# A change to a kernel

A Trainium2 kernel in raw Bass. Each change is traced through the code before it is run; then its result is given, and at the end why.

## The inputs

The reference program's inputs, by name, type and shape:

~~~text
L0_attn_x: bfloat16 [2, 1024, 256]
L0_attn_W_qkv: bfloat16 [256, 768]
L0_attn_b_qkv: bfloat16 [768]
L0_attn_W_out: bfloat16 [256, 256]
L0_attn_b_out: bfloat16 [256]
L0_ffn_router_w: float32 [16, 256]
L0_ffn_expert_bias: float32 [16]
L0_ffn_gate_proj: float32 [16, 256, 224]
L0_ffn_up_proj: float32 [16, 256, 224]
L0_ffn_down_proj: float32 [16, 224, 256]
L1_attn_Wq: float32 [256, 256]
L1_attn_Wk: float32 [256, 256]
L1_attn_Wv: float32 [256, 256]
L1_attn_Wf: float32 [32, 256]
L1_attn_bf: float32 [32]
L1_attn_Wo: float32 [256, 256]
L1_ffn_w_gate: int8 [256, 1024]
L1_ffn_w_up: int8 [256, 1024]
L1_ffn_w_down: int8 [1024, 256]
L1_ffn_s_gate: float32 [1024]
L1_ffn_s_up: float32 [1024]
L1_ffn_s_down: float32 [256]
~~~

## The kernel

This version passes the check below. Parts that the changes do not touch are left out, as marked.

~~~python
from contextlib import ExitStack
import concourse.bass as bass
from concourse import mybir
ALU = mybir.AluOpType
ACT = mybir.ActivationFunctionType
F32 = mybir.dt.float32
BF16 = mybir.dt.bfloat16
I8 = mybir.dt.int8
I32 = mybir.dt.int32
P = 128
B = 2
S = 1024
D = 256
T = B * S // P
TB = S // P
KC = D // P
EPS = 1e-5
E = 16
# ... lines 19 to 26 left out
MASKED = -1e30
class Core:
# ... lines 29 to 32 left out
    def sb(self, name, shape, dt):
        return self.ctx.enter_context(self.nc.sbuf_tensor(f"{self.tag}_{name}", shape, dt))
    def ps(self, name, shape, dt):
        return self.ctx.enter_context(self.nc.psum_tensor(f"{self.tag}_{name}", shape, dt))
    def sem(self, name):
        s = Core.semaphores.enter_context(self.nc.semaphore(f"{self.tag}_{name}"))
        Core.counted.append(s)
        return s
def clear(nc):
    with nc.Block() as block:
        @block.gpsimd
        def _(pool):
            for s in Core.counted:
# ... lines 46 to 52 stand in the diff
        block = ctx.enter_context(nc.Block())
# ... lines 54 to 61 stand in the diff
            act.dma_start(mask[:], a["mask"]).then_inc(loaded, 16)
            act.wait_ge(ident_loaded, 16)
            nc.scalar.copy(ident_b[:], ident_f[:]).then_inc(rounded, 1)
            act.wait_ge(rounded, 1)
class Norm:
# ... lines 67 to 81 left out
    def signals(self):
        self.counted, self.chain, self.std_ready, self.less_done, self.normed, self.half_set = (
            self.c.sem(n) for n in ("counted", "chain", "std_ready", "less_done", "normed", "half_set"))
# ... lines 85 to 124 left out
def normalise(nc, tag, x, xT=None, ident=None, dt=None, res=None, out=None):
    with ExitStack() as ctx:
        c = Core(nc, ctx, tag)
        added = c.sem("added")
        if res is not None:
            x_in, y, first = res
# ... lines 131 to 137 left out
        if out is not None:
            stored = c.sem("stored")
        block = ctx.enter_context(nc.Block())
        @block.gpsimd
        def _(pool):
            if res is not None:
                first.root(pool)
            if xT is not None:
                second.root(pool)
        @block.vector
        def _(dve):
            if res is not None:
# ... lines 150 to 154 left out
                for t in range(T + 1):
                    if t < T:
                        if first.rounded:
                            first.tile(dve, t, y[:, t, :], yn[:, t, :])
# ... lines 159 to 175 left out
            def _(pe):
                for g in range(T // per):
                    pe.wait_ge(second.normed, per * (g + 1))
                    if g >= 2:
                        pe.wait_ge(copied, g - 1)
                    for k in range(KC):
                        for i in range(per):
                            last = nc.tensor.transpose(turned[:, g % 2, k, i, :],
                                                       xn[:, per * g + i, k * P:(k + 1) * P], ident[:])
                    last.then_inc(turn_done, 1)
        @block.scalar
        def _(act):
            if res is not None and not first.rounded:
                for t in range(T):
                    first.tile_on_act(act, t, y[:, t, :], yn[:, t, :])
            if xT is not None:
                for g in range(T // per):
                    act.wait_ge(turn_done, g + 1)
                    nc.scalar.copy(xT[:, :, g * per * P:(g + 1) * per * P],
                                   turned[:, g % 2].rearrange("p k i n -> p k (i n)")).then_inc(copied, 1)
                act.wait_ge(copied, T // per)
        if out is not None:
            @block.sync
            def _(sp):
                o = out.rearrange("b (t p) d -> p (b t) d", p=P)
                for g in range(NG):
# ... lines 202 to 208 stand in the diff
        w_sb = c.sb("w", [P, KC, 3 * D], BF16)
        b_sb = c.sb("b", [P, 2 * KC], BF16)
        bq = c.sb("bq", [P, 2 * KC], F32)
        bv_sb = c.sb("bv", [P, D], BF16)
        qk = c.sb("qk", [P, 2 * KC, B * S], BF16)
        raw = c.sb("raw", [P, 4, 512], BF16)
# ... lines 215 to 222 stand in the diff
            sp.dma_start(w_sb[:], w.rearrange("(k p) n -> p k n", p=P)).then_inc(loaded, 16)
            sp.dma_start(b_sb[:], b[0:2 * D].rearrange("(c p) -> p c", p=P), allow_slow_non_contiguous=True).then_inc(loaded, 16)
            sp.dma_start(bv_sb[:], bv[0:1, :].broadcast_to([P, D])).then_inc(loaded, 16)
            for ch in range(2 * KC):
                rows = (q_rows if ch < KC else k_rows)
                for s in range(B):
                    sp.wait_ge(qk_ready, 4 * ch + 2 * s + 2)
                    sp.dma_start(rows[s * D + (ch % KC) * P:s * D + (ch % KC + 1) * P, :],
                                 qk[:, ch, s * S:(s + 1) * S]).then_inc(stored, 16)
            sp.wait_ge(stored, 16 * 2 * KC * B)
        @block.tensor
        def _(pe):
            pe.wait_ge(loaded, 48)
            for ch in range(2 * KC):
                for n in range(4):
                    i = 4 * ch + n
                    if i >= 4:
                        pe.wait_ge(raw_ready, i - 3)
                    for k in range(KC):
                        last = nc.tensor.matmul(acc[:, i % 4, :], w_sb[:, k, ch * P:(ch + 1) * P],
                                                xT[:, k, n * 512:(n + 1) * 512], start=(k == 0), stop=(k == KC - 1))
                    last.then_inc(acc_ready, 1)
            for t in range(T):
                if t >= 2:
                    pe.wait_ge(vraw_ready, t - 1)
                for k in range(KC):
# ... lines 249 to 254 stand in the diff
                act.wait_ge(acc_ready, i + 1)
                if i >= 4:
                    act.wait_ge(qk_ready, i - 3)
                nc.scalar.mul(raw[:, i % 4, :], acc[:, i % 4, :], 0.25 if i // 4 < KC else 1.0).then_inc(raw_ready, 1)
            for t in range(T):
                act.wait_ge(v_acc, t + 1)
                if t >= 2:
                    act.wait_ge(v_ready, t - 1)
                nc.scalar.copy(vraw[:, t % 2, :], vacc[:, t % 2, 0:D]).then_inc(vraw_ready, 1)
        @block.vector
        def _(dve):
            dve.wait_ge(loaded, 48)
            nc.vector.tensor_scalar(bq[:, 0:KC], b_sb[:, 0:KC], 0.25, None, ALU.mult).then_inc(bias_ready, 1)
            nc.vector.tensor_copy(bq[:, KC:2 * KC], b_sb[:, KC:2 * KC]).then_inc(bias_ready, 1)
            dve.wait_ge(bias_ready, 2)
            for i in range(8 * KC):
                ch = i // 4
                dve.wait_ge(raw_ready, i + 1)
                nc.vector.tensor_scalar(qk[:, ch, (i % 4) * 512:(i % 4 + 1) * 512], raw[:, i % 4, :], bq[:, ch:ch + 1],
                                        None, ALU.add).then_inc(qk_ready, 1)
            for t in range(T):
                dve.wait_ge(vraw_ready, t + 1)
# ... lines 277 to 282 left out
RING = 4
PR = 12
AHEAD = 3
HW = 32
# ... lines 287 to 291 left out
        for qb, h in ((e // 2, e % 2), (e // 2 + TB // 2, 1 - e % 2)):
# ... lines 293 to 295 left out
CHUNKS = row_chunks()
# ... lines 297 to 300 left out
def exp_steps():
    steps = []
    for half in range(2):
        for kb in range(4 * half + 4):
            q0 = max(kb, 4 * half) * P
            for h in range(2):
                steps.append((h, kb, q0, (half + 1) * 512 - q0, kb >= 4 * half))
    return steps
# ... lines 309 to 314 stand in the diff
        for h in range(2):
            out.append((qb, h, at))
            at += (qb + 1) * P
    return out, at
# ... lines 319 to 329 stand in the diff
        turned_sb = c.sb("turned_sb", [P, 4, S], BF16)
        mx = c.sb("mx", [P, 2, NI], BF16)
        total = c.sb("total", [P, 2, NI], F32)
# ... lines 333 to 337 left out
        names = ("sc_ready", "maxed", "less_max", "exp_done", "summed", "inv_ready", "p_ready", "turn_done", "pv_done", "o_free", "v_ready", "mark")
        (sc_ready, maxed, less_max, exp_done, summed, inv_ready, p_ready, turn_done, pv_done, o_free,
         v_ready, mark) = (c.sem(n) for n in names)
        copied = (c.sem("copied_even"), c.sem("copied_odd"))
        qk_loaded = (c.sem("qk_loaded0"), c.sem("qk_loaded1"))
        block = ctx.enter_context(nc.Block())
        main = units // 2 - 1
        def rounds(eng, slot):
            with eng.Fori(0, main, 1) as r:
                slot(r, 0, False)
                slot(r, 1, False)
            slot(main, 0, False)
            slot(main, 1, True)
        def after(r, j):
            return (r, 1) if j == 0 else (r + 1, 0)
        def copy_turned(eng, copy, r, j, e):
# ... lines 354 to 356 left out
            eng.wait_ge(pv_done, 2 * NI * r + n + 1)
            copy(turned_sb[:, e % 4, 0:w], turned[:, e % 2, 0:w]).then_inc(copied[e % 2], 1)
        @block.sync
        def _(sp):
            def load(r, j):
# ... lines 362 to 368 stand in the diff
                for j in range(2):
                    sp.wait_ge(sc_ready, 2 * NI * r + NI * (j + 1))
                    load(r + 1, j)
        @block.tensor
        def _(pe):
            pe.sem_inc(turn_done, 2 * NI)
            pe.sem_inc(pv_done, 4)
            def scores(r, j, e):
                qb, h, _ = ITEMS[e]
                n = NI * j + e
                if e == 0:
                    pe.wait_ge(qk_loaded[j], 64 * (r + 1))
                pe.wait_ge(maxed, 2 * NI * r + n + 1)
# ... lines 382 to 389 stand in the diff
                n = NI * j + e
                pe.wait_ge(p_ready, 2 * NI * r + n + 1)
                pe.wait_ge(copied[e % 2], NI * r + n // 2 + 1)
                for kb in range(qb + 1):
                    last = nc.tensor.transpose(turned[:, n % 2, kb * P:(kb + 1) * P],
                                               rows[:, j, at + kb * P:at + (kb + 1) * P], ident_b[:])
                last.then_inc(turn_done, 1)
            def values(r, j, e):
                qb, h, _ = ITEMS[e]
                n = NI * j + e
                if e == 0:
                    pe.wait_ge(v_ready, 2 * r + j + 1)
# ... lines 402 to 407 left out
                last.then_inc(pv_done, 1)
            for e in range(NI):
                scores(0, 0, e)
            def slot(r, j, last):
                for e in range(NI + 4):
                    if not last and e < NI:
                        scores(*after(r, j), e)
                    if 2 <= e < NI + 2:
                        turn(r, j, e - 2)
                    if e >= 4:
                        values(r, j, e - 4)
            rounds(pe, slot)
        @block.scalar
        def _(act):
            act.sem_inc(summed, 2)
            act.sem_inc(o_free, 2)
            def exp(r, j, e):
                qb, h, at = ITEMS[e]
# ... lines 426 to 428 left out
            def total_of(r, j, e):
                qb, h, at = ITEMS[e]
# ... lines 431 to 439 left out
            def slot(r, j, last):
                for e in range(NI + 2):
                    if not last and 1 <= e <= NI:
                        total_of(*after(r, j), e - 1)
                    if e - 2 in ACT_TURNED:
                        copy_turned(act, nc.scalar.copy, r, j, e - 2)
                    if not last and e < NI:
                        exp(*after(r, j), e)
                finish(r, j)
# ... lines 449 to 455 left out
        def _(pool):
            def copy_v(r, j):
                nc.gpsimd.tensor_copy(v_sb[:, j], v_units[:, 2 * r + j]).then_inc(v_ready, 1)
            copy_v(0, 0)
            def slot(r, j, last):
                if not last:
                    pool.wait_ge(pv_done, 2 * NI * r + NI * j + 4)
                    pool.sem_inc(mark)
                    copy_v(*after(r, j))
            rounds(pool, slot)
        @block.vector
        def _(dve):
# ... lines 468 to 470 left out
            def maximum(r, j, e):
                qb, h, at = ITEMS[e]
# ... lines 473 to 481 left out
            def less(r, j, e):
                qb, h, at = ITEMS[e]
# ... lines 484 to 493 left out
            def scale(r, j, e):
                qb, h, at = ITEMS[e]
# ... lines 496 to 500 left out
            def slot(r, j, last):
                for e in range(NI + 2):
# ... lines 503 to 512 left out
                        less(*after(r, j), e)
                    if e == 1:
                        inverse(r, j)
# ... lines 516 to 522 stand in the diff
        v_sb = c.sb("v", [P, RING, TB, 2, HW], dt)
        oT = c.sb("oT", [2 * HW, 2, S], F32)
        odd = c.sb("odd", [2 * HW, 2, S], F32)
        probs = c.sb("probs", [P, PR, 512], dt)
        unread = c.sb("unread", [P, SLOTS, 512], BF16)
        mx = c.sb("mx", [P, 2, 2, TB, 2], F32)
        mcol = c.sb("mcol", [P, 2, TB, 2, 64], BF16)
        row = c.ps("row", [P, SLOTS, 512], F32)
# ... lines 531 to 539 stand in the diff
        block = ctx.enter_context(nc.Block())
        main = units // RING - 1
        def rounds(eng, slot):
            with eng.Fori(0, main, 1) as g:
                for j in range(RING):
                    slot(g, j, 2)
            for j in range(RING):
                slot(main, j, min(2, RING - 1 - j))
# ... lines 548 to 550 left out
        def _(sp):
            def load(u, j):
                k_load(sp, u, k_sb[:, j], qk_loaded[j])
                q_load(sp, u, q_sb[:, j], qk_loaded[j])
            def store(u, j, g):
                sp.wait_ge(added, RING * g + j + 1)
                for h in range(2):
                    sp.dma_start(o_rows[bass.ds((u * 2 + h) * (hd + 1), hd + 1), :],
                                 oT[HW * h:HW * h + hd + 1, j % 2]).then_inc(stored[j % 2], 16)
            for k in range(2):
                sp.sem_inc(stored[k], STORED)
            for j in range(3):
                load(j, j)
            def slot(g, j, left):
                if type(g) is not int or j + 3 < RING:
                    sp.wait_ge(st_ready, NS * RING * g + NS * j + 2)
                    load(RING * g + (j + 3), (j + 3) % RING)
                store(RING * g + j, j, g)
            rounds(sp, slot)
            for k in range(2):
                sp.wait_ge(stored[k], STORED * (units // 2 + 1))
        @block.tensor
        def _(pe):
            pe.sem_inc(pv_done, PR)
            def row_chunk(g, j, i):
                qb, h, lo, w = CHUNKS[i]
                if i == 0:
                    pe.wait_ge(qk_loaded[j], 16 * loads * (g + 1))
                if i == SLOTS - 1 and (j or type(g) is not int or g):
                    pe.wait_ge(max_added, RING * g + j)
                pe.wait_ge(row_free, NC * RING * g + NC * j + i + 1)
                nc.tensor.matmul(row[:, i % SLOTS, 0:w], q_sb[:, j, qb * P:(qb + 1) * P],
                                 k_sb[:, j, h, lo:lo + w], start=True, stop=True).then_inc(row_ready, 1)
            def turn_max(g, j):
                pe.wait_ge(m_parts, 3 * RING * g + 3 * j + 3)
                pe.wait_ge(row_free, NC * RING * g + NC * (j + 1) + SLOTS)
                turned_bank = row[:, SLOTS - 1].bitcast(BF16)
                for qb in range(TB):
                    last = nc.tensor.transpose(turned_bank[:, qb * P:(qb + 1) * P],
                                               mcol[:, j % 2, qb].rearrange("p h r -> p (h r)"), ident_b[:])
                last.then_inc(turned, 1)
            def scores(g, j, s):
                h, kb, q0, w, diag = STEPS[s]
                n = NS * j + s
# ... lines 595 to 606 stand in the diff
                    pe.wait_ge(v_ready, RING * g + j + 1)
# ... lines 608 to 613 stand in the diff
                    at = HW * (2 * (kb % 2) + h)
                    last = nc.tensor.matmul(o[at:at + HW, half, q:q + w], v_sb[:, j, kb, h, :],
                                            probs[:, (NS * j + s) % PR, 0:w], start=(kb < 2), stop=(kb >= 4 * half + 2),
                                            skip_group_check=True)
                last.then_inc(pv_done, 4)
            def later(g, j, left, what):
                for i in what:
                    if i == TURN:
                        if left:
                            turn_max(*after(g, j, 1))
                    elif i >= NC // 2:
                        if left:
                            row_chunk(*after(g, j, 1), i)
                    elif left > 1:
                        row_chunk(*after(g, j, 2), i)
            for i in range(NC):
                row_chunk(0, 0, i)
            for i in range(SLOTS - 1):
                row_chunk(0, 1, i)
            turn_max(0, 0)
            for i in range(SLOTS - 1, NC // 2):
                row_chunk(0, 1, i)
            for s in range(AHEAD):
                scores(0, 0, s)
            def slot(g, j, left):
                for four in range(NS // 4):
                    for i in range(4):
                        s = 4 * four + i + AHEAD
                        if s < NS:
                            scores(g, j, s)
# ... lines 644 to 650 stand in the diff
            act.sem_inc(exp_done, AHEAD)
            act.sem_inc(o_free[0], 1)
            act.wait_ge(o_clear, 1)
            def copy_first(g, j):
                act.wait_ge(pv_done, NS * RING * g + NS * j + FIRST_HALF + PR)
                act.wait_ge(stored[j % 2], STORED * (RING // 2) * g + STORED * (j // 2 + 1))
                nc.scalar.copy(oT[:, j % 2, 0:512], o[0:2 * HW, 0, :])
                nc.scalar.copy(odd[:, j % 2, P:512], o[2 * HW:4 * HW, 0, P:512]).then_inc(o_free[0], 1)
            def copy_second(g, j):
                act.wait_ge(pv_done, NS * RING * g + NS * j + PR)
                nc.scalar.copy(oT[:, (j + 1) % 2, 512:S], o[0:2 * HW, 1])
                nc.scalar.copy(odd[:, (j + 1) % 2, 512:S], o[2 * HW:4 * HW, 1]).then_inc(o_free[1], 1)
            def slot(g, j, left):
                for s in range(NS):
                    h, kb, q0, w, _ = STEPS[s]
                    n = NS * j + s
                    act.wait_ge(st_ready, NS * RING * g + n + 1)
                    act.wait_ge(pv_done, NS * RING * g + NS * j + 4 * (s // 4 + 1))
                    nc.scalar.activation(probs[:, n % PR, 0:w], st[:, n % AHEAD, 0:w], ACT.Exp).then_inc(exp_done, 1)
                    if s == 3:
                        copy_second(g, j)
                    if s == 12:
                        copy_first(g, j)
# ... lines 674 to 676 left out
        def _(pool):
            def copy_v(u, j):
                nc.gpsimd.tensor_copy(v_sb[:, j % RING, :, :, 0:hd + 1], v_units[:, u]).then_inc(v_ready, 1)
            def add_odd(g, j):
                pool.wait_ge(o_free[1], RING * g + j + 2)
                pool.sem_inc(mark)
                to = oT[0:2 * HW, j % 2, P:S]
                nc.gpsimd.tensor_tensor(out=to, in0=to, in1=odd[:, j % 2, P:S], op=ALU.add).then_inc(added, 1)
# ... lines 685 to 697 stand in the diff
            nc.vector.memset(o[:, 1], 0.0).then_inc(o_clear, 1)
            nc.vector.memset(mcol[:], 0.0).then_inc(m_clear, 1)
            dve.wait_ge(m_clear, 1)
            def max_of(g, j, i):
                qb, h, lo, w = CHUNKS[i]
                at = S - (qb + 1) * P + lo
                dve.wait_ge(row_ready, NC * RING * g + NC * j + i + 1)
                dve.wait_ge(row_free, NC * RING * g + NC * j + i + 1)
                dve.sem_inc(mark)
                nc.vector.tensor_tensor_reduce(
                    out=unread[:, i % SLOTS, 0:w], in0=row[:, i % SLOTS, 0:w], in1=mask[:, at:at + w], scale=1.0,
                    scalar=-3e38, op0=ALU.add, op1=ALU.max,
                    accum_out=mx[:, j % 2, lo // 512, qb, h:h + 1]).then_inc(row_free, 1)
            def parts_of_max(g, j):
                m, top = mcol[:, j % 2], mx[:, j % 2, 0]
                n = 3 * RING * g + 3 * j
                dve.wait_ge(row_free, NC * RING * g + NC * (j + 1) + SLOTS)
# ... lines 715 to 717 left out
                nc.vector.tensor_scalar(m[:, :, :, m_row], top, -1.0, None, ALU.mult).then_inc(m_parts, 1)
                dve.wait_ge(m_parts, n + 2)
                nc.vector.scalar_tensor_tensor(out=m[:, :, :, m_row + 1], in0=top, scalar=-1.0,
                                               in1=m[:, :, :, m_row], op0=ALU.mult, op1=ALU.subtract).then_inc(m_parts, 1)
# ... lines 722 to 733 left out
            def slot(g, j, left):
# ... lines 735 to 747 left out
def project_out(nc, tag, att, w, bias, y, norm, ident):
    per = 4
    with ExitStack() as ctx:
# ... lines 751 to 754 left out
        raw_ready = c.sem("raw_ready")
# ... lines 756 to 758 left out
        loaded, turn_done, attT_ready, acc_ready, y_ready = (
            c.sem(n) for n in ("loaded", "turn_done", "attT_ready", "acc_ready", "y_ready"))
        block = ctx.enter_context(nc.Block())
        @block.sync
        def _(sp):
            sp.dma_start(w_sb[:], w.rearrange("(k p) n -> p k n", p=P)).then_inc(loaded, 16)
            sp.dma_start(b_sb[:], bias[0:1, :].broadcast_to([P, D])).then_inc(loaded, 16)
# ... lines 766 to 791 left out
        def _(act):
            for g in range(T // per):
                act.wait_ge(turn_done, g + 1)
                if g >= 2:
                    act.wait_ge(acc_ready, per * (g - 1))
                nc.scalar.copy(attT[:, g % 2], turned[:, g % 2]).then_inc(attT_ready, 1)
# ... lines 798 to 811 left out
def project_rows(nc, tag, o_rows, w, of_head, y, norm):
    hd = D // H1
    pieces = B * S // 512
    rows = o_rows.rearrange("(b k h r) n -> b k h r n", b=B, k=KC, r=hd + 1)
    with ExitStack() as ctx:
# ... lines 817 to 823 left out
        w_loaded, head_loaded, sums_loaded, inverted, spread, divided, acc_ready, y_ready = (c.sem(n) for n in (
            "w_loaded", "head_loaded", "sums_loaded", "inverted", "spread", "divided", "acc_ready", "y_ready"))
        loaded = [c.sem(f"loaded{n}") for n in range(pieces)]
        block = ctx.enter_context(nc.Block())
        def load(eng, n, k):
            b, lo = n // 2, n % 2 * 512
            eng.dma_start(o[:, n, k, :], rows[b, k, :, 0:hd, lo:lo + 512]).then_inc(loaded[n], 16)
        @block.sync
        def _(sp):
            sp.dma_start(sums[:], o_rows.rearrange("(h r) n -> h r n", r=hd + 1)[:, hd, :]).then_inc(sums_loaded, 16)
            for n in range(pieces):
                load(sp, n, 0)
        @block.scalar
        def _(act):
            act.dma_start(head_sb[:], of_head).then_inc(head_loaded, 16)
            for n in range(pieces):
                load(act, n, 1)
                if n == 0:
                    act.dma_start(w_sb[:], w.rearrange("(k p) n -> p k n", p=P)).then_inc(w_loaded, 16)
            for t in range(T):
                act.wait_ge(acc_ready, t + 1)
                nc.scalar.copy(y[:, t, :], acc[:, t % 2, 0:D]).then_inc(y_ready, 1)
        @block.vector
        def _(dve):
            dve.wait_ge(sums_loaded, 16)
            for half in range(2):
                at = slice(half * 512, (half + 1) * 512)
# ... lines 851 to 888 left out
def router(nc, xT, rw, bias, wts):
    with ExitStack() as ctx:
# ... lines 891 to 903 left out
        loaded, split_done, acc_ready, chain, ex_ready = (
            c.sem(n) for n in ("loaded", "split_done", "acc_ready", "chain", "ex_ready"))
        block = ctx.enter_context(nc.Block())
        @block.sync
        def _(sp):
            sp.dma_start(r_sb[:], rw.rearrange("(k p) e -> p k e", p=P)).then_inc(loaded, 16)
            sp.dma_start(b_sb[:], bias[0:1, :].broadcast_to([P, E])).then_inc(loaded, 16)
        @block.tensor
        def _(pe):
            pe.wait_ge(split_done, 4)
            for t in range(T):
                for n in range(3 * KC):
                    last = nc.tensor.matmul(acc[:, t, :], xT[:, n % KC, t * P:(t + 1) * P],
                                            parts[:, n // KC, n % KC, :], start=(n == 0), stop=(n == 3 * KC - 1))
            last.then_inc(acc_ready, 1)
        @block.scalar
        def _(act):
            act.wait_ge(chain, 3)
            nc.scalar.activation(ex[:], lm[:], ACT.Exp).then_inc(ex_ready, 1)
        @block.vector
        def _(dve):
            dve.wait_ge(loaded, 32)
            def step(i, ins):
# ... lines 927 to 952 left out
def experts(nc, xT, wts, gate, up, down, y, norm):
    with ExitStack() as ctx:
# ... lines 955 to 970 left out
        block = ctx.enter_context(nc.Block())
        main = E // 2 - 1
# ... lines 973 to 975 left out
        def rounds(eng, expert):
            with eng.Fori(0, main, 1) as r:
                expert(r, 0, False)
                expert(r, 1, False)
            expert(main, 0, False)
            expert(main, 1, True)
# ... lines 982 to 1000 left out
        def _(pool):
            def split(r, j, first):
# ... lines 1003 to 1008 left out
                def step(i, ins):
# ... lines 1010 to 1058 left out
        def _(act):
            def expert(r, j, last):
                for m in range(8):
                    n = 8 * j + m
                    act.wait_ge(gu_ready, 16 * r + n + 1)
                    act.wait_ge(act_ready, 16 * r + n + 1)
                    nc.scalar.activation(th[:, n % 2, :], gu[0:IC, n % 2, 0, :], ACT.Tanh, scale=0.5).then_inc(th_ready, 1)
            rounds(act, expert)
# ... lines 1067 to 1106 left out
def qkv1(nc, xT, wq, wk, wv, wf, bf, q_rows, k_rows, c_rows, v_units, k_sb):
    hd = D // H1
    with ExitStack() as ctx:
# ... lines 1110 to 1128 left out
        loaded, acc_ready, qf_ready, split_done, v_acc, v_out, f_acc, gates, f_chain, c_stored, set_ones = (c.sem(n) for n in names)
        stored = [c.sem("stored_a"), c.sem("stored_b")]
        block = ctx.enter_context(nc.Block())
# ... lines 1132 to 1203 left out
        def _(dve):
            def gate_step(i):
# ... lines 1206 to 1212 left out
                elif i == 1:
                    ins = nc.vector.tensor_tensor(out=zr[:], in0=za[:], in1=zr[:], op=ALU.add)
# ... lines 1215 to 1220 left out
                elif i == 3 + B:
                    ins = nc.vector.tensor_tensor(out=crest[:], in0=nsum[:], in1=cparts[:, 0], op=ALU.subtract)
                elif i == 4 + B:
                    ins = nc.vector.tensor_copy(cparts[:, 1], crest[:])
                else:
                    ins = nc.vector.tensor_tensor(out=cparts[:, 2], in0=crest[:], in1=cparts[:, 1], op=ALU.subtract)
                ins.then_inc(f_chain, 1)
            for n in range(16):
# ... lines 1229 to 1233 left out
                def step(i, ins):
# ... lines 1235 to 1243 left out
        def _(pool):
            nc.gpsimd.memset(ones[:], 1.0).then_inc(set_ones, 1)
            nc.gpsimd.memset(v_units[:, :, :, :, hd:hd + 1], 1.0).then_inc(set_ones, 1)
            nc.gpsimd.memset(k_sb[:], 0.0).then_inc(set_ones, 1)
            pool.wait_ge(set_ones, 3)
def int8_mlp(nc, xT, wg, wu, wdn, sg, su, sd, y, norm):
    with ExitStack() as ctx:
# ... lines 1251 to 1270 left out
        block = ctx.enter_context(nc.Block())
        @block.sync
        def _(sp):
            sp.dma_start(raw[:, 0], wg.rearrange("(k p) n -> p k n", p=P)).then_inc(g_loaded, 16)
            sp.dma_start(raw[:, 1], wu.rearrange("(k p) n -> p k n", p=P)).then_inc(u_loaded, 16)
            sp.dma_start(rawd[:], wdn.rearrange("(k p) n -> p k n", p=P)).then_inc(d_loaded, 16)
            sp.dma_start(s_sb[:, 0], sg.rearrange("(c p) -> p c", p=P), allow_slow_non_contiguous=True).then_inc(s_loaded, 16)
            sp.dma_start(s_sb[:, 1], su.rearrange("(c p) -> p c", p=P), allow_slow_non_contiguous=True).then_inc(s_loaded, 16)
            sp.dma_start(sd_sb[:], sd[0:1, :].broadcast_to([P, D])).then_inc(s_loaded, 16)
# ... lines 1280 to 1331 left out
        def _(pool):
            pool.wait_ge(d_loaded, 16)
            nc.gpsimd.tensor_copy(wd_sb[:], rawd[:].bitcast(I8)).then_inc(wd_ready, 1)
# ... lines 1335 to 1352 left out
        def _(dve):
# ... lines 1354 to 1383 left out
            for g in range(NG):
                for i in range(GT):
# ... lines 1386 to 1390 left out
                    nc.vector.tensor_tensor(out=y[:, n, :], in0=dn[:, n % 4, 0:D], in1=sd_sb[:], op=ALU.mult).then_inc(y_ready, 1)
                    if n:
                        dve.wait_ge(y_ready, n)
# ... lines 1394 to 1400 stand in the diff
          for n, r in (("q1_rows", B * D), ("k1_rows", B * D), ("c1_rows", B * H1))}
    data = 6 * hd
    with ExitStack() as ctx:
        c1 = Core(nc, ctx, "l1")
        v_units = c1.sb("v_units", [P, units, TB, 2, hd + 1], F32)
        k_sb = c1.sb("k", [P, RING, 2, S], BF16)
        o_rows = nc.dram_tensor("o1_rows", (B * H1 * (hd + 1), S), F32, kind="Internal").ap()
        with ExitStack() as s:
            xT = Core(nc, s, "l1").sb("xT", [P, KC, B * S], F32)
# ... lines 1410 to 1413 left out
        def part_rows(sp, u, of_head, src, sem, at, first, count, repeat=False):
            planes = src.rearrange("(a r) n -> a r n", a=3)
            for h in range(2):
                rows = planes[first:first + (1 if repeat else count), bass.ds(u * (2 * hd) + h * hd, hd), :]
                if repeat:
                    rows = rows.broadcast_to([count, hd, S])
                sp.dma_start(of_head(h)[64 * h + hd * at:64 * h + hd * (at + count), :], rows).then_inc(sem, 16)
        def q_load(sp, u, q, sem):
            part_rows(sp, u, lambda h: q, dr["q1_rows"], sem, 0, 0, 3, True)
            part_rows(sp, u, lambda h: q, dr["q1_rows"], sem, 3, 1, 2, True)
            part_rows(sp, u, lambda h: q, dr["q1_rows"], sem, 5, 2, 1)
            for h in range(2):
                sp.dma_start(q[64 * h + data:64 * (h + 1), :], a["q_tail"]).then_inc(sem, 16)
        def k_load(sp, u, k, sem):
            part_rows(sp, u, lambda h: k[:, h], dr["k1_rows"], sem, 0, 0, 3)
            part_rows(sp, u, lambda h: k[:, h], dr["k1_rows"], sem, 3, 0, 2)
            part_rows(sp, u, lambda h: k[:, h], dr["k1_rows"], sem, 5, 0, 1)
            for h in range(2):
# ... lines 1432 to 1438 stand in the diff
        c = Core(nc, ctx, "all")
        x_sb = c.sb("x", [P, T, D], BF16)
        y = c.sb("y", [P, T, D], F32)
# ... lines 1442 to 1453 stand in the diff
            hd, heads = 16, 16
            units = B * heads // 2
# ... lines 1456 to 1466 stand in the diff
        clear(nc)
        norm = Norm(nc, Core(nc, ctx, "res"), False)
        with ExitStack() as layer:
# ... lines 1470 to 1476 stand in the diff
            clear(nc)
            norm.signals()
            int8_mlp(nc, xT, a["w_gate"], a["w_up"], a["w_down"], a["s_gate"], a["s_up"], a["s_down"], y, norm)
            normalise(nc, "r3", xf, res=(xf, y, norm), out=out)
        clear(nc)
def kernel(**inputs):
    import numpy as _np
# ... lines 1484 to 1489 left out
    arrays = {
        "x": i["L0_attn_x"], "w_qkv": i["L0_attn_W_qkv"], "b_qkv": i["L0_attn_b_qkv"],
        "b_v": i["L0_attn_b_qkv"][2 * D:].reshape(1, D), "w_out": i["L0_attn_W_out"],
        "b_out": i["L0_attn_b_out"].reshape(1, D),
        "router_w": i["L0_ffn_router_w"].T, "expert_bias": i["L0_ffn_expert_bias"].reshape(1, E),
        "gate": i["L0_ffn_gate_proj"], "up": i["L0_ffn_up_proj"], "down": i["L0_ffn_down_proj"],
        "wq": i["L1_attn_Wq"].T, "wk": i["L1_attn_Wk"].T, "wv": i["L1_attn_Wv"].T, "wf": i["L1_attn_Wf"].T,
        "wo": i["L1_attn_Wo"].T, "bf": i["L1_attn_bf"].reshape(H1, 1),
        "w_gate": i["L1_ffn_w_gate"].view(_np.int32), "w_up": i["L1_ffn_w_up"].view(_np.int32),
        "w_down": i["L1_ffn_w_down"].view(_np.int32),
# ... lines 1500 to 1506 stand in the diff
        "q_tail": _np.repeat((_np.arange(16) < 3).astype(bf16)[:, None], S, axis=1),
    }
    feed, aps = {}, {}
    for name, v in arrays.items():
        v = _np.ascontiguousarray(v)
        feed[f"in_{name}"] = v
        aps[name] = nc.dram_tensor(f"in_{name}", v.shape, _mybir.dt.from_np(v.dtype), kind="ExternalInput").ap()
# ... lines 1514 to 1517 left out
~~~

## The check

Each version is built for the chip and then run in the instruction-level simulator with its race detector on. The run must end, and the outputs must be finite and agree with the reference within bounds. A version can fail by a data race, a semaphore race, a deadlock, NaN or inf, wrong values, a read of memory that it has not written, or a refusal by the build. The simulator fills memory that was never written with NaN and refuses most reads of bytes that still belong to an earlier tile. The race detector takes semaphore waits and drains, with what follows from them, as order. Queue order serves between TensorE's matmuls and transposes, except in the row-tile case below; on another engine it does not order a compute instruction's write after an earlier compute instruction's read, whatever the distance. It also counts as data races, when nothing orders them, two engines on one PSUM bank and 32-partition quadrant, reads included; two matmuls from different row tiles of one tiling mode into one bank and quadrant; and two Pool instructions in which different Q7 cores both read or both write the same 16 partitions, the cores being counted from each operand's start partition. A wait on an engine's compute instruction covers its earlier compute instructions. Most reads of SBUF or PSUM bytes last written under another tensor's name are refused, padding included.

## Change 1, to the kernel above

~~~diff
--- before.py
+++ after.py
@@ -46,7 +46,7 @@
                 pool.sem_clear(s)
     Core.counted.clear()
     Core.semaphores.close()
-def load_stage(nc, x_sb, ident_f, ident_b, mask, late, a):
+def load_stage(nc, x_sb, ident_f, ident_b, mask, a):
     with ExitStack() as ctx:
         c = Core(nc, ctx, "load")
         ident_loaded, loaded, rounded = (c.sem(n) for n in ("ident_loaded", "loaded", "rounded"))
@@ -54,8 +54,7 @@
         @block.sync
         def _(sp):
             sp.dma_start(x_sb[:], a["x"].rearrange("b (t p) d -> p (b t) d", p=P)).then_inc(loaded, 16)
-            sp.dma_start(late[:], a["late"]).then_inc(loaded, 16)
-            sp.wait_ge(loaded, 48)
+            sp.wait_ge(loaded, 32)
         @block.scalar
         def _(act):
             act.dma_start(ident_f[:], a["identity"]).then_inc(ident_loaded, 16)
@@ -202,7 +201,7 @@
                     sp.wait_ge(added, GT * (g + 1))
                     sp.dma_start(o[:, GT * g:GT * (g + 1), :], x[:, GT * g:GT * (g + 1), :]).then_inc(stored, 16)
                 sp.wait_ge(stored, 16 * NG)
-def qkv0(nc, xT, w, b, bv, q_rows, k_rows, v_units):
+def qkv0(nc, xT, w, b, bv, q_rows, k_rows, v_units, q_heads, k_heads):
     hd, heads = 16, 16
     with ExitStack() as ctx:
         c = Core(nc, ctx, "qkv0")
@@ -215,8 +214,8 @@
         vraw = c.sb("vraw", [P, 2, D], BF16)
         acc = c.ps("acc", [P, 4, 512], F32)
         vacc = c.ps("vacc", [P, 2, 512], F32)
-        names = ("loaded", "bias_ready", "acc_ready", "raw_ready", "qk_ready", "v_acc", "vraw_ready", "v_ready", "stored")
-        loaded, bias_ready, acc_ready, raw_ready, qk_ready, v_acc, vraw_ready, v_ready, stored = (c.sem(n) for n in names)
+        names = ("loaded", "bias_ready", "acc_ready", "raw_ready", "qk_ready", "v_acc", "vraw_ready", "v_ready", "stored", "rows_clear")
+        loaded, bias_ready, acc_ready, raw_ready, qk_ready, v_acc, vraw_ready, v_ready, stored, rows_clear = (c.sem(n) for n in names)
         block = ctx.enter_context(nc.Block())
         @block.sync
         def _(sp):
@@ -249,6 +248,11 @@
                     last = nc.tensor.matmul(vacc[:, t % 2, 0:D], xT[:, k, t * P:(t + 1) * P],
                                             w_sb[:, k, 2 * D:3 * D], start=(k == 0), stop=(k == KC - 1))
                 last.then_inc(v_acc, 1)
+        @block.gpsimd
+        def _(pool):
+            nc.gpsimd.memset(q_heads[:], 0.0).then_inc(rows_clear, 1)
+            nc.gpsimd.memset(k_heads[:], 0.0).then_inc(rows_clear, 1)
+            pool.wait_ge(rows_clear, 2)
         @block.scalar
         def _(act):
             for i in range(8 * KC):
@@ -309,6 +313,10 @@
 STEPS = exp_steps()
 NS = len(STEPS)
 FIRST_HALF = 8
+MASK_PAIRS = tuple(s for s in range(0, NS, 2) if STEPS[s][4])
+MASKS = len(MASK_PAIRS)
+def masks_by(step):
+    return sum(s < step for s in MASK_PAIRS)
 def items():
     out, at = [], 0
     for qb in range(TB):
@@ -319,11 +327,9 @@
 ITEMS, COLS = items()
 NI = len(ITEMS)
 ACT_TURNED = (1, 3, 5, 7, 9, 11)
-def rounded_attention(nc, units, hd, q_rows, k_rows, v_units, att, mask, ident_b):
+def rounded_attention(nc, units, hd, q_rows, k_rows, q_sb, k_sb, v_units, att, mask, ident_b):
     with ExitStack() as ctx:
         c = Core(nc, ctx, "a0")
-        q_sb = c.sb("q", [P, 2, S], BF16)
-        k_sb = c.sb("k", [P, 2, S], BF16)
         v_sb = c.sb("v", [P, 2, TB, 2 * hd], BF16)
         rows = c.sb("rows", [P, 2, COLS], BF16)
         unread = c.sb("unread", [P, 2, S], BF16)
@@ -362,7 +368,7 @@
                 for h in range(2):
                     at = (2 * r + j) * (2 * hd) + h * hd
                     sp.dma_start(q_sb[32 * h:32 * h + hd, j], q_rows[bass.ds(at, hd), :]).then_inc(qk_loaded[j], 16)
-                    sp.dma_start(k_sb[32 * h:32 * h + hd, j], k_rows[bass.ds(at, hd), :]).then_inc(qk_loaded[j], 16)
+                    sp.dma_start(k_sb[32 * h:32 * h + hd, j, h], k_rows[bass.ds(at, hd), :]).then_inc(qk_loaded[j], 16)
             load(0, 0)
             load(0, 1)
             with sp.Fori(0, main, 1) as r:
@@ -382,8 +388,8 @@
                 for lo in range(0, (qb + 1) * P, 512):
                     w = min(512, (qb + 1) * P - lo)
                     last = nc.tensor.matmul(sc[:, n % 2, lo // 512, 0:w],
-                                            q_sb[32 * h:32 * h + hd, j, qb * P:(qb + 1) * P],
-                                            k_sb[32 * h:32 * h + hd, j, lo:lo + w], start=True, stop=True)
+                                            q_sb[:, j, qb * P:(qb + 1) * P],
+                                            k_sb[:, j, h, lo:lo + w], start=True, stop=True)
                 last.then_inc(sc_ready, 1)
             def turn(r, j, e):
                 qb, h, at = ITEMS[e]
@@ -516,7 +522,7 @@
                         scale(r, j, 0)
                         scale(r, j, 1)
             rounds(dve, slot)
-def attention(nc, tag, units, hd, m_row, dt, q_load, k_load, loads, k_sb, v_units, o_rows, mask, late, ident_b):
+def attention(nc, tag, units, hd, m_row, dt, q_load, k_load, loads, k_sb, v_units, o_rows, mask, ident_b):
     with ExitStack() as ctx:
         c = Core(nc, ctx, tag)
         q_sb = c.sb("q", [P, RING, S], BF16)
@@ -531,9 +537,9 @@
         st = c.ps("st", [P, AHEAD, 512], F32)
         o = c.ps("o", [4 * HW, 2, 512], F32)
         names = ("row_ready", "row_free", "turned", "max_added", "m_parts", "m_clear", "st_ready", "exp_done",
-                 "pv_done", "v_ready", "o_clear", "added", "v_clear", "mark")
+                 "pv_done", "v_ready", "o_clear", "added", "v_clear", "masked", "mark")
         (row_ready, row_free, turned, max_added, m_parts, m_clear, st_ready, exp_done, pv_done, v_ready,
-         o_clear, added, v_clear, mark) = (c.sem(n) for n in names)
+         o_clear, added, v_clear, masked, mark) = (c.sem(n) for n in names)
         o_free = [c.sem("o_free_first"), c.sem("o_free_second")]
         stored = [c.sem("stored_a"), c.sem("stored_b")]
         qk_loaded = [c.sem(f"qk_loaded{j}") for j in range(RING)]
@@ -595,12 +601,8 @@
                 if s == 0:
                     pe.wait_ge(max_added, RING * g + j + 1)
                 pe.wait_ge(exp_done, NS * RING * g + n + 1)
-                last = nc.tensor.matmul(st[:, n % AHEAD, 0:w], k_sb[:, j, h, kb * P:(kb + 1) * P],
-                                        q_sb[:, j, q0:q0 + w], start=True, stop=True)
-                if diag:
-                    last = nc.tensor.matmul(st[:, n % AHEAD, 0:P], ident_b[:], late[:], start=False, stop=True,
-                                            skip_group_check=True)
-                last.then_inc(st_ready, 1)
+                nc.tensor.matmul(st[:, n % AHEAD, 0:w], k_sb[:, j, h, kb * P:(kb + 1) * P],
+                                 q_sb[:, j, q0:q0 + w], start=True, stop=True).then_inc(st_ready, 1)
             def values(g, j, four):
                 half = STEPS[4 * four][2] // 512
                 if four == 0:
@@ -608,6 +610,8 @@
                 if four == half * FIRST_HALF // 4:
                     pe.wait_ge(o_free[half], RING * g + j + 1)
                 pe.wait_ge(exp_done, NS * RING * g + NS * j + 4 * (four + 1) + AHEAD)
+                if STEPS[4 * four][4]:
+                    pe.wait_ge(masked, MASKS * RING * g + MASKS * j + masks_by(4 * (four + 1)))
                 for s in range(4 * four, 4 * (four + 1)):
                     h, kb, q0, w, diag = STEPS[s]
                     q = q0 - 512 * half
@@ -644,7 +648,9 @@
                         elif left:
                             scores(*after(g, j, 1), s - NS)
                         later(g, j, left, LATER[four][i])
-                    values(g, j, four)
+                        if i == 1 and four:
+                            values(g, j, four - 1)
+                values(g, j, NS // 4 - 1)
             rounds(pe, slot)
         @block.scalar
         def _(act):
@@ -685,13 +691,34 @@
             nc.gpsimd.memset(v_sb[:], 0.0).then_inc(v_clear, 1)
             pool.wait_ge(v_clear, 1)
             copy_v(0, 0)
-            def slot(g, j, left):
+            def causal(g, j, s):
+                n = NS * j + s
+                pool.wait_ge(exp_done, NS * RING * g + n + 2 + AHEAD)
+                pool.sem_inc(mark)
+                first = probs[:, n % PR:n % PR + 2, 0:P]
+                nc.gpsimd.affine_select(first, first, [[0, 2], [1, P]], ALU.is_ge, 0.0, base=0,
+                                        channel_multiplier=-1).then_inc(masked, 1)
+            def slot(g, j, left, before):
                 if left:
                     pool.wait_ge(pv_done, NS * RING * g + NS * j + PR)
                     pool.sem_inc(mark)
                     copy_v(RING * g + j + 1, j + 1)
-                add_odd(g, j)
-            rounds(pool, slot)
+                for s in MASK_PAIRS[:MASKS // 2]:
+                    causal(g, j, s)
+                if before is not None:
+                    add_odd(*before)
+                for s in MASK_PAIRS[MASKS // 2:]:
+                    causal(g, j, s)
+            def previous(g, j):
+                return (g, j - 1) if j else (g - 1, RING - 1)
+            for j in range(RING):
+                slot(0, j, 2, previous(0, j) if j else None)
+            with pool.Fori(1, main, 1) as g:
+                for j in range(RING):
+                    slot(g, j, 2, previous(g, j))
+            for j in range(RING):
+                slot(main, j, min(2, RING - 1 - j), previous(main, j))
+            add_odd(main, RING - 1)
         @block.vector
         def _(dve):
             dve.sem_inc(row_free, SLOTS)
@@ -1394,7 +1421,7 @@
                         norm.count(n - 1, y)
             dve.wait_ge(y_ready, T)
             norm.count(T - 1, y)
-def forget_attention(nc, a, x1, xf, y, norm, ident_f, ident_b, mask, late):
+def forget_attention(nc, a, x1, xf, y, norm, ident_f, ident_b, mask):
     hd = D // H1
     units = B * H1 // 2
     dr = {n: nc.dram_tensor(n, (3 * r, S), BF16, kind="Internal").ap()
@@ -1432,7 +1459,7 @@
                 sp.dma_start(k[64 * h + data:64 * h + data + 3, h, :],
                              dr["c1_rows"].rearrange("(a r) n -> a r n", a=3)[:, bass.ds(u * 2 + h, 1), :]).then_inc(sem, 16)
                 sp.dma_start(k[64 * h + data + 3:64 * h + data + 5, h, :], a["one_rows"]).then_inc(sem, 16)
-        attention(nc, "a1", units, hd, data + 3, F32, q_load, k_load, 18, k_sb, v_units, o_rows, mask, late, ident_b)
+        attention(nc, "a1", units, hd, data + 3, F32, q_load, k_load, 18, k_sb, v_units, o_rows, mask, ident_b)
         project_rows(nc, "o1", o_rows, a["wo"], a["of_head"], y, norm)
 def program(nc, a, out):
     with ExitStack() as ctx:
@@ -1442,12 +1469,11 @@
         ident_f = c.sb("ident_f", [P, P], F32)
         ident_b = c.sb("ident_b", [P, P], BF16)
         mask = c.sb("mask", [P, S], F32)
-        late = c.sb("late", [P, P], BF16)
         xf = c.sb("xf", [P, T, D], F32)
         xT_bf = c.sb("xT_bf", [P, KC, B * S], BF16)
         q0_rows = nc.dram_tensor("q0_rows", (B * D, S), BF16, kind="Internal").ap()
         k0_rows = nc.dram_tensor("k0_rows", (B * D, S), BF16, kind="Internal").ap()
-        load_stage(nc, x_sb, ident_f, ident_b, mask, late, a)
+        load_stage(nc, x_sb, ident_f, ident_b, mask, a)
         with ExitStack() as layer:
             c0 = Core(nc, layer, "l0")
             x1 = x_sb
@@ -1456,11 +1482,13 @@
             v_units = c0.sb("v_units", [P, units, TB, 2 * hd], BF16)
             y0 = c0.sb("y0", [P, T, D], BF16)
             att = c0.sb("att", [P, TB, B * D], BF16)
+            q_heads = c0.sb("q_heads", [P, 2, S], BF16)
+            k_heads = c0.sb("k_heads", [P, 2, 2, S], BF16)
             with ExitStack() as s:
                 xT = Core(nc, s, "l0").sb("xT", [P, KC, B * S], BF16)
                 normalise(nc, "n0", x_sb, xT, ident_b, BF16)
-                qkv0(nc, xT, a["w_qkv"], a["b_qkv"], a["b_v"], q0_rows, k0_rows, v_units)
-            rounded_attention(nc, units, hd, q0_rows, k0_rows, v_units, att, mask, ident_b)
+                qkv0(nc, xT, a["w_qkv"], a["b_qkv"], a["b_v"], q0_rows, k0_rows, v_units, q_heads, k_heads)
+            rounded_attention(nc, units, hd, q0_rows, k0_rows, q_heads, k_heads, v_units, att, mask, ident_b)
             norm = Norm(nc, Core(nc, layer, "n1r"), True)
             project_out(nc, "o0", att, a["w_out"], a["b_out"], y0, norm, ident_b)
             normalise(nc, "n1", x1, xT_bf, ident_b, BF16, res=(x_sb, y0, norm))
@@ -1470,7 +1498,7 @@
             wts = Core(nc, layer, "m0").sb("wts", [P, T, E], F32)
             router(nc, xT_bf, a["router_w"], a["expert_bias"], wts)
             experts(nc, xT_bf, wts, a["gate"], a["up"], a["down"], y, norm)
-        forget_attention(nc, a, x1, xf, y, norm, ident_f, ident_b, mask, late)
+        forget_attention(nc, a, x1, xf, y, norm, ident_f, ident_b, mask)
         with ExitStack() as layer:
             xT = Core(nc, layer, "m1").sb("xT", [P, KC, B * S], F32)
             normalise(nc, "n3", xf, xT, ident_f, F32, res=(xf, y, norm))
@@ -1500,7 +1528,6 @@
         "s_gate": i["L1_ffn_s_gate"], "s_up": i["L1_ffn_s_up"], "s_down": i["L1_ffn_s_down"].reshape(1, D),
         "identity": _np.eye(P, dtype=_np.float32),
         "mask": _np.where(_np.arange(S)[None, :] - (S - P) > _np.arange(P)[:, None], _np.float32(MASKED), _np.float32(0)),
-        "late": _np.where(_np.arange(P)[None, :] < _np.arange(P)[:, None], MASKED, 0.0).astype(bf16),
         "of_head": (_np.arange(B * H1)[:, None, None, None] == _np.arange(B)[None, :, None, None] * H1
                     + (_np.arange(KC)[:, None] * P + _np.arange(P)[None, :])[None, None] // (D // H1)).astype(_np.float32),
         "one_rows": _np.ones((2, S), dtype=bf16),
~~~

### Trace

1. Hunks in order.
 - `load_stage` drops `late`; final wait 48→32.
 - `qkv0` gains a Pool block that zeroes `q_heads`, `k_heads`; new semaphore `rows_clear`.
 - `MASK_PAIRS`, `MASKS`, `masks_by` are added.
 - `rounded_attention` takes q and k from outside; k loads go to `[.., j, h]`; scores contract 128 rows.
 - `attention` gains `masked`; `scores` loses the second matmul; `values` waits on `masked` and is issued one group later.
 - Pool gains `causal`; `add_odd` moves; unit round 0 is peeled.
 - `late` leaves `program`, `forget_attention` and the inputs.

2. `load_stage`. Two DMAs remain on `loaded`, `x_sb` and `mask`: 16+16=32. `ident_loaded` is separate. The wait is exact.

3. Zeroed heads. Are all 128 rows written before the first matmul? Pool memsets both whole tensors and `pool.wait_ge(rows_clear, 2)` runs before the block ends; the loads stand in a later block. Then DMAs overwrite rows 32h to 32h+16 under the same names. `k_heads[:, j, h]` holds only head h's rows; the other head's q rows meet zeros, so the product is unchanged. `qk_loaded` still receives four DMAs, 64 per load. The reload waits for `sc_ready` at `2*NI*r + NI*(j+1)`, after all reads. Both heads now use the full array, so no pair of row tiles remains. Space grows by 4 KiB in the attention and 12 KiB around it; the known tensors sit far below 208 KiB.

4. Mask constants. Half 0 has 4·2=8 steps and half 1 has 8·2=16, so NS=24. Diagonal steps are 0..7 and 16..23. `MASK_PAIRS` = 0,2,4,6,16,18,20,22 and MASKS=8. Each pair is two heads of one kb. With PR=12 and n even, `n % PR` is at most 10, so the slice of two stays inside `probs`.

5. Does `affine_select` keep the right side? Partition is the key and column the query; the value is `q - p`, kept if at least 0, else 0.0. The removed `late` masked column < row. Same triangle, and the diagonal step starts at q0=kb·128, so columns 0:P are right. Operands are SBUF float32, which Pool may touch; all its operands start at partition 0, so cores keep the same partitions.

6. `causal` timing. It waits for `n + 2 + AHEAD`; `exp_done` starts at 3, so exps n and n+1 are done. `values` waits for `masked` at 8j + 2, 4 for groups 0, 1, and 6, 8 for groups 4, 5. Groups 2 and 3 hold no diagonal steps. Reuse of a slot: exp s waits `pv_done` at `24j + 4*(s//4+1)` with 12 preset, which is the PV three groups earlier; that PV waited for `masked`. So ACT's rewrite follows Pool's write through PE. Closed on the same slots at every trip.

7. Does the later `values` deadlock? In trip four=1, i=1, PE issues scores 8, needing exp 5; exp 5 follows `copy_second` at s=3, which needs all PVs of the previous unit, issued at that slot's end. Then `values(0)` needs exp 3 and `causal(0)`, `causal(2)`, and Pool's preceding `copy_v` needs the same earlier PVs. In four=2, scores 12 need exp 9, then `values(1)` is issued; `copy_first` after exp 12 needs it. In four=3, `values(2)` needs `o_free[1]` at j+1, given by `copy_second(j)`. In four=5, scores of the next unit's step 0 need exp 21, which needs PV group 2. The tail `values(5)` needs exp 23 (group 2 again) and `masked` 8j+8. No cycle.

8. `add_odd` moved. In slot j it handles j−1 and waits `o_free[1]` at j+1, raised by `copy_second(j)` at s=3; the preceding `causal(6)` already needed exp 7. `copy_first(j)` needs the store of j−2, whose add ran in slot j−1. `sp` loads unit j+3 before `store(j)`, so PE's lookahead of two units is fed. Peeling: g=0 explicit, `Fori(1, main, 1)`, then main; `previous(g,0)` gives `(g-1, 3)`; the final add is `(main, 3)`. With hd=8 (row budget 6·hd+5 ≤ 64 makes it plausible; H1's line is left out) units=32 and main=7. The final `copy_second` would be in the omitted ACT lines; the old `add_odd(main, 3)` needed the same count.

9. PSUM. `scores` writes `st` alone; `o` half 0 is read by `copy_first` while PE writes half 1, another bank, and `values(0)` of the next unit waits for `o_free[0]`. PE's start and stop are still set per `st` matmul, now single.

10. Values before the select. Previously PE added `MASKED` so exp of a future key gave 0. Now `nc.scalar.activation(probs..., st..., ACT.Exp)` takes future keys raw, less a maximum that `max_of` took with `mask` added. Can it overflow? The score holds cumulative gate sums, so a key up to 127 later gets minus the sum of up to 127 log gates, a positive exponent. With neutral gates (log 0.5 = −0.69) that is about 88, while float32 exp overflows near 88.7. The gate bias and weights are not printed, so the size cannot be settled. An inf there would be overwritten with 0.0 by a select before PE reads it, provided the select does not multiply; the outputs would then be right. A finiteness check on intermediate writes would still catch it.

11. Leftovers. `late` vanishes from every printed call and from `arrays`. `masked` is incremented by Pool only, in order, reaching 256 over 32 units. The two-dimensional pattern matches the `[2, P]` free shape.

12. Weighing. Synchronisation, indices and zero rows close on printed lines. The riskiest new access is Pool's in-place write of `probs`, closed by the `masked` wait before PV and `pv_done` before the next exp. The remaining risk is an inf from the unmasked exp, possible rather than shown. A pass is the likelier forecast, with E the main alternative.

Verdict before the run: it passes the check (chance of passing: 62 in 100).

### Result

The version produced NaN or inf.

~~~text
NonfiniteError: dt.float32@a1_st_set:[[1536, 128], [1, 384]]_acted has 623 nonfinite elements, 1.2674967447916665%
~~~

## Trying a fix

Step 10 names it: the check stops `a1`'s Exp on `st`, 623 of 128·384 elements, before `affine_select`. Dropping the `late` matmul set it off. The diagonal exponents need a ceiling before Exp; past keys lie at or below about 0, so ACT can clamp there without `late`.

~~~diff
--- before.py
+++ after.py
@@ -538,7 +538,7 @@
         o = c.ps("o", [4 * HW, 2, 512], F32)
         names = ("row_ready", "row_free", "turned", "max_added", "m_parts", "m_clear", "st_ready", "exp_done",
-                 "pv_done", "v_ready", "o_clear", "added", "v_clear", "masked", "mark")
+                 "pv_done", "v_ready", "o_clear", "added", "v_clear", "masked", "capped", "mark")
         (row_ready, row_free, turned, max_added, m_parts, m_clear, st_ready, exp_done, pv_done, v_ready,
-         o_clear, added, v_clear, masked, mark) = (c.sem(n) for n in names)
+         o_clear, added, v_clear, masked, capped, mark) = (c.sem(n) for n in names)
         o_free = [c.sem("o_free_first"), c.sem("o_free_second")]
         stored = [c.sem("stored_a"), c.sem("stored_b")]
@@ -669,9 +669,14 @@
             def slot(g, j, left):
                 for s in range(NS):
-                    h, kb, q0, w, _ = STEPS[s]
+                    h, kb, q0, w, diag = STEPS[s]
                     n = NS * j + s
                     act.wait_ge(st_ready, NS * RING * g + n + 1)
                     act.wait_ge(pv_done, NS * RING * g + NS * j + 4 * (s // 4 + 1))
-                    nc.scalar.activation(probs[:, n % PR, 0:w], st[:, n % AHEAD, 0:w], ACT.Exp).then_inc(exp_done, 1)
+                    score = st[:, n % AHEAD, 0:w]
+                    if diag:
+                        nc.scalar.activation(score, score, ACT.Relu, scale=-1.0).then_inc(capped, 1)
+                        act.wait_ge(capped, 2 * MASKS * RING * g + 2 * MASKS * j + 2 * masks_by(s) + 1 - s % 2)
+                    nc.scalar.activation(probs[:, n % PR, 0:w], score, ACT.Exp,
+                                         scale=-1.0 if diag else 1.0).then_inc(exp_done, 1)
                     if s == 3:
                         copy_second(g, j)
~~~

On diagonal steps Relu of the negated score, then Exp of its negative, gives exp(min(x, 0)): at most 1 for future keys, which Pool then zeroes, and unchanged for past ones up to rounding of the maximum. `capped` rises 16 times a unit, and the formula counts 1 to 8, then 9 to 16. ACT's in-place write follows `st_ready`, and PE's reuse still waits for `exp_done`. The first run of `causal` may yet hide a second fault. Chance of passing: 77 in 100.

The patched version passed the check.

The run confirms that the clamp ends the failure and that the delayed `values` and `causal` pass too; the patched version was not run on a chip. It cures the fault: future keys reach Exp at no more than 0. It adds one ACT instruction and a wait on 16 of 24 steps per unit, over all `w` columns although only 0:P hold future keys. That past keys lie near or below 0 rests on left-out lines that apply the maximum.

## Why change 1 failed

The rule: a maximum bounds only the keys over which it was taken. `max_of` takes it with `mask` added, so a future key's score may exceed it by any amount. By step 10's reading of gates whose code is left out, the sums in `c1_rows` raise that excess with each later key. Until the change, `late` put `MASKED` on those scores before Exp.

On a chip the selected 0.0 may discard the inf (not run).

The trace in hindsight. Step 10 reached the mechanism and step 12 then discounted it: "The remaining risk is an inf from the unmasked exp, possible rather than shown". Step 10's own estimate for gates of one half was 127·0.693 = 88.0 against 88.7. That leaves under 0.7 for smaller gates and for differences in q·k, over every block and unit, so on that estimate overflow was the likelier outcome; the gates themselves are not printed.

Step 10 also remarked that a select would overwrite the inf and leave the outputs right, but added that a check on intermediate writes would catch it. That is what happened: the check lists NaN or inf as a failure of its own, and it stopped at an intermediate result.

The counts for `masked`, `exp_done` and `pv_done` in steps 4, 6 and 7 hold on recount, and the patched version passed with them unchanged.

To carry over. When a mask moves from before the exp to after it, bound the unmasked exponent against the maximum that is subtracted, and do not count an estimate just below the float32 limit as safe under a check that inspects intermediate values.
